# A change to a kernel

A Trainium2 kernel in Tile for eight cores. Each change is traced through the code before it is run; then its result is given, and at the end why.

## The inputs

From the reference program:

~~~python
kernel_name = 'mk_macaron_d1_jaxref_r8_0dc3fc'
~~~

The reference program's inputs, by name, type and shape, before any split over the cores:

~~~text
L0_attn_hidden_states: bfloat16 [16, 256, 128]
L0_attn_Wq: bfloat16 [128, 128]
L0_attn_Wk: bfloat16 [128, 128]
L0_attn_Wv: bfloat16 [128, 128]
L0_attn_Wo: bfloat16 [128, 128]
L0_ffn_gate_w: bfloat16 [8, 128]
L0_ffn_expert_bias: bfloat16 [8]
L0_ffn_w1: bfloat16 [8, 128, 352]
L0_ffn_w2: bfloat16 [8, 352, 128]
L0_ffn_w3: bfloat16 [8, 128, 352]
~~~

## The kernel

This version passes the check below.

~~~python
import numpy as np
import concourse.tile as tile
import concourse.bass as bass
from concourse import mybir
from concourse.masks import make_identity
from concourse.libnrt import PhysicalAddress, logical_to_physical_core_id
from concourse.kernels.custom_comms.operand import get_peer_info
BF = mybir.dt.bfloat16
F32 = mybir.dt.float32
I32 = mybir.dt.int32
ACTF = mybir.ActivationFunctionType
ALU = mybir.AluOpType
AX = mybir.AxisListType
ET = mybir.EngineType
NE, D, HID = 8, 128, 352
KC = (128, 128, 96)
EPS = 1e-5
LIMIT = 255.0 * 2 ** 16
LNEXP = "natural_log_exp_and_others"
def input_shard_spec():
    return {"L0_attn_hidden_states": (("core_a", "core_b", "hbm"), None, None)}
def constants():
    t = np.zeros((128, 39), np.float32)
    for p in range(128):
        t[p, (p % 32) // 8] = 1.0
        t[p, 4:12] = np.arange(8) - 100
        t[p, 12:20] = 8.0 ** np.arange(8)
        t[p, 20] = p if p < 8 else 0
        for e in range(8):
            t[p, 21 + e] = 1.0 if p < e else (-100.0 if p == e else 0.0)
        t[p, 29] = 1.0
        t[p, 38] = -LIMIT
        if p < 8:
            t[p, 30 + p] = p
    return t
def drive(main, side, every=1):
    for _ in main:
        for _ in range(every):
            next(side, None)
    for _ in side:
        pass
def kernel(tc, ins, outs):
    nc = tc.nc
    x_d = ins["L0_attn_hidden_states"]
    out = outs[0]
    V, S, G, T = nc.vector, nc.scalar, nc.gpsimd, nc.tensor
    tab_d = nc.inline_tensor(constants(), name="ctab")
    with tc.sbuf_pool(name="const", bufs=1) as cp, tc.sbuf_pool(name="work", bufs=1) as wp, \
            tc.psum_pool(name="ps", bufs=1, reuse_waits="tile") as pp_, \
            tc.manual_schedule(engines={ET.PE, ET.DVE, ET.Activation}):
        nbufs = {"S": 4, "a": 1, "m": 1, "o": 1, "y": 1}
        turn = [0]
        def bank(shape, dt, tags):
            turn[0] += 1
            tag = tags[turn[0] % len(tags)]
            return pp_.tile(shape, dt, name="ps_" + tag, tag=tag, bufs=nbufs[tag])
        S.preload_act_table_set(LNEXP)
        xb = cp.tile([128, 4, D], BF, name="xb")
        nc.sync.dma_start(out=xb[:].rearrange("p (b c) d -> p b c d", b=2),
                          in_=x_d.rearrange("b (p c) d -> p b c d", c=2))
        gate = cp.tile([8, D], BF, name="gate")
        nc.scalar.dma_start(out=gate[:], in_=ins["L0_ffn_gate_w"][:, :])
        tab = cp.tile([128, 39], F32, name="tab")
        nc.scalar.dma_start(out=tab[:], in_=tab_d[:, :])
        bias = cp.tile([128, NE], BF, name="bias")
        nc.scalar.dma_start(out=bias[:], in_=ins["L0_ffn_expert_bias"].rearrange("(o e) -> o e", o=1).to_broadcast([128, NE]))
        w1 = cp.tile([128, NE, HID], BF, name="w1")
        w3 = cp.tile([128, NE, HID], BF, name="w3")
        w2 = cp.tile([128, NE, 3, D], BF, name="w2")
        for lo, hi_ in ((0, 4), (4, 8)):
            for t, nm in ((w1, "L0_ffn_w1"), (w3, "L0_ffn_w3")):
                nc.sync.dma_start(out=t[:, lo:hi_, :], in_=ins[nm][lo:hi_, :, :].rearrange("e d h -> d e h"))
            nc.sync.dma_start(out=w2[:, lo:hi_, 0:2, :],
                              in_=ins["L0_ffn_w2"][lo:hi_, 0:256, :].rearrange("e (p k) d -> p e k d", k=2))
            nc.sync.dma_start(out=w2[0:96, lo:hi_, 2, :],
                              in_=ins["L0_ffn_w2"][lo:hi_, 256:352, :].rearrange("e p d -> p e d"))
        wqkvo = cp.tile([128, 4, D], BF, name="wqkvo")
        for i, nm in enumerate(("Wq", "Wk", "Wv", "Wo")):
            nc.sync.dma_start(out=wqkvo[:, i, :], in_=ins["L0_attn_" + nm][:, :])
        ident = cp.tile([128, 128], BF, name="ident")
        make_identity(nc, ident[:])
        epst = cp.tile([128, 1], F32, name="epst")
        G.memset(epst[:], EPS)
        cb = cp.tile([128, 39], BF, name="cb")
        G.tensor_copy(cb[:], tab[:])
        hmask = tab[:, 0:4]
        iota = tab[:, 4:12]
        pow8 = tab[:, 12:20]
        ecol = cb[:, 20:21]
        tri = cb[:, 21:29]
        ones = cb[:, 29:30]
        ediag = cb[:, 30:38]
        huge = cb[:, 38:39]
        zero = cp.tile([128, 512], BF, name="zero")
        G.memset(zero[:], 0.0)
        mhalf = cp.tile([128, 2], F32, name="mhalf")
        G.memset(mhalf[:], -0.5)
        Pm = cp.tile([128, 8], BF, name="Pm")
        us = cp.tile([128, 1], BF, name="us")
        w8 = cp.tile([128, 1], BF, name="w8")
        sT = cp.tile([128, 512], BF, name="sT")
        for t in (Pm, us, w8, sT):
            G.memset(t[:], 0.0)
        vaug = [cp.tile([128, 2, 16, 9], BF, name="vaug%d" % b) for b in range(2)]
        for b in range(2):
            G.memset(vaug[b][:, :, :, 8:9], 1.0)
        gT = cp.tile([128, 2, NE], BF, name="gT")
        gW = cp.tile([128, 2, NE], BF, name="gW")
        x1T = [wp.tile([128, 512], BF, name="x1T%d" % b) for b in range(2)]
        wT = cp.tile([128, 4, D], BF, name="wT")
        hiT = wp.tile([128, 512], BF, name="hiT")
        hb = [wp.tile([128, 512], BF, name="hb%d" % k) for k in range(3)]
        xs = [wp.tile([128, 512], BF, name="xs%d" % i) for i in range(2)]
        ez = wp.tile([128, 4, NE], F32, name="ez")
        mk = wp.tile([128, 4, NE], BF, name="mk")
        wgt = wp.tile([128, 4, NE], BF, name="wgt")
        x1 = [wp.tile([128, 2, D], F32, name="x1_%d" % b) for b in range(2)]
        x2 = [wp.tile([128, 2, D], F32, name="x2_%d" % b) for b in range(2)]
        kT = [wp.tile([128, 256], BF, name="kT%d" % b) for b in range(2)]
        qm = [wp.tile([128, 4, 256], BF, name="qm%d" % b) for b in range(2)]
        mine = [wp.tile([128, 2, D], BF, name="mine%d" % b) for b in range(2)]
        every = [wp.tile([128, 8, 256], BF, name="every%d" % b) for b in range(2)]
        for b in range(2):
            G.memset(every[b][:], 0.0)
        ofin = [None, None]
        unsafe = [None, None]
        idle_bank = [None]
        def warm(n):
            for _ in range(n if idle_bank[0] is not None else 0):
                T.matmul(idle_bank[0][:], lhsT=ident[:], rhs=zero[:], start=True, stop=True, skip_group_check=True)
        def copy(eng):
            return S.copy if eng is S else eng.tensor_copy
        def rsqrt_act(var, n, tag):
            r = wp.tile([128, n], F32, name="rstd", tag=tag + "rs")
            S.activation(r[:], var, ACTF.Ln, bias=epst[:])
            S.activation(r[:], r[:], ACTF.Exp, scale=-0.5)
            return r
        def rsqrt_pool(var, tag):
            r = wp.tile([128, 2], F32, name="rstd", tag=tag + "rs")
            G.tensor_scalar(r[:], var, EPS, None, op0=ALU.add)
            G.tensor_tensor(r[:], r[:], mhalf[:], op=ALU.pow)
            return r
        def ln_stats(x, n, tag):
            st = wp.tile([128, n, 6], F32, name="st", tag=tag + "st")
            mv = wp.tile([128, n, 2], F32, name="mv", tag=tag + "mv")
            for c in range(n):
                V.bn_stats(st[:, c, :], x[:, c, :])
            for c in range(n):
                V.bn_aggr(mv[:, c, :], st[:, c, :])
            return mv
        def gate_prep(tags):
            gs = cp.tile([8, 1], F32, name="gs")
            V.tensor_reduce(gs[:], gate[:], axis=AX.X, op=ALU.add)
            V.tensor_scalar(gs[:], gs[:], 1.0 / D, None, op0=ALU.mult)
            gh = cp.tile([8, 2, D], BF, name="gh")
            V.tensor_scalar(gh[:, 0, :], gate[:], gs[:], None, op0=ALU.subtract)
            V.scalar_tensor_tensor(gh[:, 1, :], gate[:], gs[:], gh[:, 0, :], op0=ALU.subtract, op1=ALU.subtract)
            pg = bank([128, 2, NE], BF, tags)
            for i in range(2):
                T.transpose(pg[:, i, :], gh[:, i, :], ident[0:8, 0:8])
            V.tensor_copy(gT[:], pg[:])
        def bc(t, n):
            return t.unsqueeze(2).to_broadcast([128, n, NE])
        def transposes(srcs, dst, tags, ev):
            pt = bank([128, len(srcs) * 128], BF, tags)
            for i, s in enumerate(srcs):
                T.transpose(pt[:, i * 128:(i + 1) * 128], s, ident[:])
            warm(2)
            copy(ev)(dst, pt[:])
        def select(rstd, c0, n, key):
            cs = slice(c0, c0 + n)
            sm = wp.tile([128, n], F32, name="sm", tag=key + "sm")
            V.tensor_reduce(sm[:], ez[:, cs, :], axis=AX.X, op=ALU.add)
            sel = wp.tile([128, n, NE], F32, name="sel", tag=key + "sel")
            for c in range(n):
                V.scalar_tensor_tensor(sel[:, c, :], bias[:], sm[:, c:c + 1], ez[:, c0 + c, :], op0=ALU.mult, op1=ALU.add)
            top = wp.tile([128, n, 8], F32, name="top", tag=key + "top")
            for c in range(n):
                V.max(top[:, c, :], sel[:, c, :])
            V.tensor_tensor(mk[:, cs, :], sel[:], top[:, :, 1:2].to_broadcast([128, n, NE]), op=ALU.is_ge)
            rr = wp.tile([128, n], F32, name="rr", tag=key + "rr")
            V.reciprocal(rr[:], sm[:])
            V.tensor_tensor(rr[:], rr[:], rstd[:], op=ALU.mult)
            return rr
        def weigh(rr, c0, n):
            for c in range(n):
                V.scalar_tensor_tensor(wgt[:, c0 + c, :], ez[:, c0 + c, :], rr[:, c:c + 1], mk[:, c0 + c, :],
                                       op0=ALU.mult, op1=ALU.mult)
        def listing(rr, c0, n, key, tags, ev, res):
            pc = bank([8, 1], F32, tags)
            for c in range(4):
                T.matmul(pc[:], lhsT=mk[:, c, :], rhs=ones, start=c == 0, stop=c == 3)
            warm(1)
            V.tensor_scalar(us[0:8, :], pc[:], 0.5, None, op0=ALU.is_gt)
            weigh(rr, c0, n)
            px = bank([8, 1], F32, tags)
            T.matmul(px[:], lhsT=tri, rhs=us[:], start=True, stop=True)
            ps = bank([8, 512], BF, tags)
            for c in range(4):
                T.transpose(ps[:, c * 128:(c + 1) * 128], wgt[:, c, :], ident[:])
            warm(1)
            junk = wp.tile([8, 8], F32, name="junk", tag=key + "junk")
            with nc.allow_low_precision(reason="powers of eight"):
                V.scalar_tensor_tensor(junk[:], iota[0:8, :], px[:], pow8[0:8, :],
                                       op0=ALU.is_equal, op1=ALU.mult, accum_out=w8[0:8, :])
            V.tensor_scalar(Pm[0:8, :], iota[0:8, :], px[:], None, op0=ALU.is_equal)
            copy(ev)(sT[0:8, :], ps[:])
            pl = bank([1, 65], F32, tags)
            for b in range(2 if unsafe[0] is not None else 0):
                T.matmul(pl[:, 32 * b + 1:32 * b + 33], lhsT=huge, rhs=unsafe[b][:], start=b == 0, stop=True,
                         skip_group_check=True)
            T.matmul(pl[:, 0:1], lhsT=w8[:], rhs=ecol, start=unsafe[0] is None, stop=True, skip_group_check=True)
            warm(1)
            li = wp.tile([1, 1], I32, name="li", tag=key + "li")
            if unsafe[0] is None:
                V.tensor_copy(li[:], pl[:, 0:1])
            else:
                V.tensor_reduce(li[:], pl[:], axis=AX.X, op=ALU.max)
            res.append(li)
        def first_router(res, tags):
            xT = wp.tile([128, 512], BF, name="xT")
            transposes([xb[:, c, :] for c in range(4)], xT[:], tags, S)
            mv = ln_stats(xb, 4, "r1")
            gate_prep(tags)
            rstd = rsqrt_act(mv[:, :, 1], 4, "r1")
            lg = bank([128, 4, NE], F32, tags)
            for c in range(4):
                for j in range(2):
                    T.matmul(lg[:, c, :], lhsT=xT[:, c * 128:(c + 1) * 128], rhs=gT[:, j, :], start=j == 0, stop=j == 1)
            warm(4)
            m = wp.tile([128, 4], F32, name="m", tag="r1m")
            V.tensor_reduce(m[:], lg[:], axis=AX.X, op=ALU.max)
            z = wp.tile([128, 4, NE], F32, name="z", tag="r1z")
            V.tensor_tensor(z[:], lg[:], bc(m[:], 4), op=ALU.subtract)
            V.tensor_tensor(z[:], z[:], bc(rstd[:], 4), op=ALU.mult)
            hi = wp.tile([128, 4, D], BF, name="hi", tag="r1hi")
            for c in range(4):
                V.tensor_scalar(hi[:, c, :], xb[:, c, :], mv[:, c, 0:1], None, op0=ALU.subtract)
            S.activation(ez[:], z[:], ACTF.Exp)
            S.preload_act_table(ACTF.Silu)
            transposes([hi[:, c, :] for c in range(4)], hiT[:], tags, S)
            listing(select(rstd, 0, 4, "r1"), 0, 4, "r1", tags, S, res)
        def gate_parts(b, tags):
            xh = wp.tile([128, 2, D], BF, name="xh", tag="xh", bufs=2)
            xl = wp.tile([128, 2, D], BF, name="xl", tag="xl", bufs=2)
            G.tensor_copy(xh[:], x1[b][:])
            G.tensor_tensor(xl[:], x1[b][:], xh[:], op=ALU.subtract)
            yield
            transposes([xh[:, 0, :], xh[:, 1, :], xl[:, 0, :], xl[:, 1, :]], x1T[b][:], tags, V)
        def gate_through_wo(tags):
            pg = bank([128, NE], F32, tags)
            for j in range(2):
                T.matmul(pg[:], lhsT=wqkvo[:, 3, :], rhs=gT[:, j, :], start=j == 0, stop=j == 1)
            V.tensor_copy(gW[:, 0, :], pg[:])
            V.tensor_tensor(gW[:, 1, :], pg[:], gW[:, 0, :], op=ALU.subtract)
        def second(b, tags, ev, res, then_silu, guard=True):
            key = "s%d" % b
            o = ofin[b]
            rl = wp.tile([128, 2, 16, 1], F32, name="rl", tag="rl", bufs=2)
            V.reciprocal(rl[:], o[:, :, :, 8:9])
            if guard:
                cl = wp.tile([128, 2, 16, 1], F32, name="cl", tag="cl")
                G.tensor_scalar(cl[:], rl[:], 1e-30, 1e20, op0=ALU.max, op1=ALU.min)
                G.tensor_tensor(cl[:], cl[:], rl[:], op=ALU.subtract)
                unsafe[b] = wp.tile([128, 32], BF, name="unsafe%d" % b)
                G.tensor_scalar(unsafe[b][:], cl[:].rearrange("p a h d -> p (a h d)"), 0.0, 1.0, op0=ALU.is_equal, op1=ALU.subtract)
            ao = wp.tile([128, 2, 16, 8], BF, name="ao", tag="ao", bufs=2)
            V.tensor_tensor(ao[:].rearrange("p a h d -> p (a h) d"), o[:].rearrange("p a h d -> p (a h) d")[:, :, 0:8],
                            rl[:].rearrange("p a h d -> p (a h) d").to_broadcast([128, 32, 8]), op=ALU.mult)
            yield
            aoT = wp.tile([128, 256], BF, name="aoT", tag="aoT", bufs=2)
            transposes([ao[:, sc, :, :].rearrange("p h d -> p (h d)") for sc in range(2)], aoT[:], tags, ev)
            yield
            py = bank([128, 2, D], F32, tags)
            for sc in range(2):
                T.matmul(py[:, sc, :], lhsT=aoT[:, sc * 128:(sc + 1) * 128], rhs=wT[:, 3, :], start=True, stop=True)
            lg = bank([128, 2, NE], F32, ["y" if guard else "S"])
            for c in range(2):
                xh, xl, at = (t[:, o_ + c * 128:o_ + (c + 1) * 128] for t, o_ in ((x1T[b], 0), (x1T[b], 256), (aoT, 0)))
                terms = [(xh, gT, 0), (xh, gT, 1), (xl, gT, 0), (at, gW, 0), (at, gW, 1)]
                for i, (l, g, j) in enumerate(terms):
                    T.matmul(lg[:, c, :], lhsT=l, rhs=g[:, j, :], start=i == 0, stop=i == 4)
            warm(4)
            V.tensor_tensor(x2[b][:], py[:], x1[b][:], op=ALU.add)
            mv = ln_stats(x2[b], 2, key)
            yield
            rstd = rsqrt_pool(mv[:, :, 1], key) if guard and not then_silu else rsqrt_act(mv[:, :, 1], 2, key)
            m = wp.tile([128, 2], F32, name="m", tag=key + "m")
            V.tensor_reduce(m[:], lg[:], axis=AX.X, op=ALU.max)
            z = wp.tile([128, 2, NE], F32, name="z", tag=key + "z")
            V.tensor_tensor(z[:], lg[:], bc(m[:], 2), op=ALU.subtract)
            hi = wp.tile([128, 2, D], BF, name="hi", tag=key + "hi")
            if then_silu:
                V.tensor_tensor(z[:], z[:], bc(rstd[:], 2), op=ALU.mult)
            for c in range(2):
                V.tensor_scalar(hi[:, c, :], x2[b][:, c, :], mv[:, c, 0:1], None, op0=ALU.subtract)
            if not then_silu:
                yield
                V.tensor_tensor(z[:], z[:], bc(rstd[:], 2), op=ALU.mult)
                yield
            S.activation(ez[:, 2 * b:2 * b + 2, :], z[:], ACTF.Exp)
            if then_silu:
                S.preload_act_table(ACTF.Silu)
            pt = bank([128, 256], BF, tags)
            for c in range(2):
                T.transpose(pt[:, c * 128:(c + 1) * 128], hi[:, c, :], ident[:])
            warm(4)
            yield
            rr = select(rstd, 2 * b, 2, key)
            if then_silu:
                copy(ev)(hiT[:, b * 256:(b + 1) * 256], pt[:])
                listing(rr, 2, 2, key, tags, S, res)
            else:
                yield
                copy(ev)(hiT[:, b * 256:(b + 1) * 256], pt[:])
                weigh(rr, 0, 2)
        why = "expert numbers and their count, made on chip from one-hot rows"
        def ffn(li, tags, yout, otherwise=None):
            pick = Pm if li is not None else ident
            def scaled(i):
                sb = bank([128, 512], F32, tags)
                T.matmul(sb[:], lhsT=pick[:, i:i + 1].to_broadcast([128, 128]), rhs=sT[:], start=True, stop=True)
                if i:
                    sc = wp.tile([128, 512], BF, name="sc", tag="sc", bufs=2)
                    S.copy(sc[:], sb[:])
                    return sc
                return sb
            def scale(i, sb):
                V.tensor_tensor(xs[i % 2][:], hiT[:], sb[:], op=ALU.mult)
            scale(0, scaled(0))
            if li is not None:
                W = nc.values_load(li[0:1, 0:1], engines=[ET.PE, ET.DVE, ET.Activation], min_val=0, max_val=2 ** 31 - 1,
                                   skip_runtime_bounds_check_because=why)
                ids = [(W >> (3 * i)) & 7 for i in range(8)]
                yout.append(bank([128, 4, D], F32, ["y"]))
            else:
                ids = list(range(8))
            y = yout[0]
            def mm2(e, k, first):
                M = KC[k]
                for c in range(4):
                    T.matmul(y[:, c, :], lhsT=hb[k][0:M, c * 128:(c + 1) * 128],
                             rhs=w2[0:M, bass.ds(e, 1), k, :].rearrange("p o d -> p (o d)"),
                             start=first and k == 0 and c == 0, stop=True, skip_group_check=True)
            def block(i):
                sb = None
                for k in range(3):
                    M = KC[k]
                    pair = tuple(bank([128, 512], F32, tags) for _ in range(2))
                    for dst, w in zip(pair, (w1, w3)):
                        wk = w[:, bass.ds(ids[i], 1), k:256:2] if k < 2 else w[:, bass.ds(ids[i], 1), 256:352]
                        T.matmul(dst[0:M, :], lhsT=wk.rearrange("p o d -> p (o d)"), rhs=xs[i % 2][:], start=True, stop=True)
                    sl = wp.tile([128, 512], BF, name="sl", tag="sl", bufs=3)
                    S.activation(sl[0:M, :], pair[0][0:M, :], ACTF.Silu)
                    if k == 0 and i < 7:
                        sb = scaled(i + 1)
                    if i > 0:
                        mm2(ids[i - 1], k, i == 1)
                    if k == 1 and i < 7:
                        scale(i + 1, sb)
                    V.tensor_tensor(hb[k][0:M, :], sl[0:M, :], pair[1][0:M, :], op=ALU.mult)
                    yield
            def deep(i):
                with tc.If(W > 8 ** i - 1, preferred_fallthrough_block=False) as c:
                    for _ in block(i):
                        pass
                    if i < 7:
                        deep(i + 1)
                    else:
                        for k in range(3):
                            mm2(ids[7], k, False)
                        if otherwise is not None:
                            with tc.If(W > int(LIMIT) - 1, preferred_fallthrough_block=False):
                                otherwise()
                with c.Else():
                    for k in range(3):
                        mm2(ids[i - 1], k, False)
            yield
            yield from block(0)
            yield from block(1)
            yield from block(2)
            if li is not None:
                deep(3)
            else:
                for i in range(3, 8):
                    yield from block(i)
                for k in range(3):
                    mm2(7, k, False)
        def prep(b, y, tags, idle):
            V.scalar_tensor_tensor(x1[b][:], y[:, 2 * b:2 * b + 2, :], 0.5, xb[:, 2 * b:2 * b + 2, :], op0=ALU.mult, op1=ALU.add)
            mv = ln_stats(x1[b], 2, "at%d" % b)
            yield
            rstd = rsqrt_act(mv[:, :, 1], 2, "at%d" % b) if idle else rsqrt_pool(mv[:, :, 1], "at%d" % b)
            yield
            xn = wp.tile([128, 2, D], BF, name="xn", tag="xn", bufs=2)
            for c in range(2):
                V.tensor_scalar(xn[:, c, :], x1[b][:, c, :], mv[:, c, 0:1], rstd[:, c:c + 1], op0=ALU.subtract, op1=ALU.mult)
            yield
            xnT = wp.tile([128, 256], BF, name="xnT", tag="xnT", bufs=2)
            transposes([xn[:, 0, :], xn[:, 1, :]], xnT[:], tags, S if idle else V)
            yield
            pq = bank([128, 256], F32, tags)
            pk = bank([128, 256], F32, tags)
            T.matmul(pq[:], lhsT=wT[:, 0, :], rhs=xnT[:], start=True, stop=True)
            T.matmul(pk[:], lhsT=wT[:, 1, :], rhs=xnT[:], start=True, stop=True)
            qT = wp.tile([128, 256], BF, name="qT", tag="qT", bufs=2)
            V.tensor_copy(qT[:], pq[:])
            copy(S if idle else V)(kT[b][:], pk[:])
            if not idle:
                yield
            for j in range(4):
                V.tensor_scalar(qm[b][:, j, :], qT[:], hmask[:, j:j + 1], None, op0=ALU.mult)
            yield
            pv = bank([128, 2, D], F32, tags)
            for c in range(2):
                T.matmul(pv[:, c, :], lhsT=xnT[:, c * 128:(c + 1) * 128], rhs=wT[:, 2, :], start=True, stop=True)
            V.tensor_copy(vaug[b][:, :, :, 0:8], pv[:].rearrange("p c (h d) -> p c h d", d=8))
        def attn():
            tiles = [(b, n, tci, gi) for b in range(2) for n in range(4) for tci in range(2) for gi in range(2)]
            sps, pts = {}, {}
            def score(t):
                b, n, tci, gi = tiles[t]
                g = n % 2 * 2 + gi
                r = slice(32 * g, 32 * g + 32)
                sps[t] = bank([128, 2, 256], F32, ["S"])
                T.matmul(sps[t][:], lhsT=kT[b][r, tci * 128: tci * 128 + 128],
                         rhs=qm[b][r, n // 2 * 2:n // 2 * 2 + 2, :], start=True, stop=True)
            def pv(b, n, q):
                gi, jj = q // 2, q % 2
                h = 4 * (n % 2 * 2 + gi) + 2 * (n // 2) + jj
                first = n == 0 and q == 0
                if first:
                    ofin[b] = bank([128, 2, 16, 9], F32, ["o"])
                o = ofin[b]
                for sc in range(2):
                    for tci in range(2):
                        T.matmul(o[:, sc, h, :], lhsT=pts[b, n, tci, gi][:, jj, sc * 128:(sc + 1) * 128],
                                 rhs=vaug[b][:, tci, h, :], start=first and sc == 0 and tci == 0,
                                 stop=tci == 1, skip_group_check=True)
            for t in range(4):
                score(t)
            yield
            for t in range(32):
                b, n, tci, gi = tiles[t]
                pe = wp.tile([128, 2, 256], BF, name="pe", tag="pe", bufs=12)
                S.activation(pe[:], sps[t][:], ACTF.Exp, scale=float(1 / np.sqrt(8)))
                pts[tiles[t]] = pe
                if t % 2:
                    for u in (t + 3, t + 4):
                        if u < 32:
                            score(u)
                    if t % 16 >= 4:
                        for u in (t - 5, t - 4):
                            pv(u // 16, u % 16 // 4, u % 4)
                if t == 15 or t == 31:
                    for u in range(t - 3, t + 1):
                        pv(b, 3, u % 4)
                yield
        def attn_with_max(b):
            ofin[b] = o = bank([128, 2, 16, 9], F32, ["o"])
            first = True
            for g in range(4):
                r = slice(32 * g, 32 * g + 32)
                for j in range(4):
                    for sc in range(2):
                        ss = slice(sc * 128, sc * 128 + 128)
                        s_ = bank([128, 256], F32, ["S"])
                        T.matmul(s_[:], lhsT=qm[b][r, j, ss], rhs=kT[b][r, :], start=True, stop=True)
                        top = wp.tile([128, 1], F32, name="rowmax", tag="rowmax", bufs=2)
                        V.tensor_reduce(top[:], s_[:], axis=AX.X, op=ALU.max)
                        V.tensor_scalar(top[:], top[:], -float(1 / np.sqrt(8)), None, op0=ALU.mult)
                        p_ = wp.tile([128, 256], BF, name="prow", tag="prow", bufs=2)
                        S.activation(p_[:], s_[:], ACTF.Exp, scale=float(1 / np.sqrt(8)), bias=top[:])
                        pT = wp.tile([128, 256], BF, name="pT", tag="pT", bufs=2)
                        transposes([p_[:, 0:128], p_[:, 128:256]], pT[:], ["m", "a"], V)
                        for tci in range(2):
                            T.matmul(o[:, sc, 4 * g + j, :], lhsT=pT[:, tci * 128:(tci + 1) * 128],
                                     rhs=vaug[b][:, tci, 4 * g + j, :], start=first, stop=tci == 1,
                                     skip_group_check=True)
                            first = False
        def chain(*gens):
            for g in gens:
                yield from g
        def step(g, n=1):
            for _ in range(n):
                next(g, None)
        wide = ["S", "S", "S", "S", "a", "m", "o"]
        busy = ["m", "a"]
        r1 = []
        idle_bank[0] = bank([128, 512], F32, ["y"])
        warm(2)
        first_router(r1, ["m", "o", "S"])
        idle_bank[0] = None
        ys = []
        f0 = ffn(r1[0], wide, ys)
        step(f0, 7)
        pw = bank([128, 512], BF, ["o"])
        for i in range(4):
            T.transpose(pw[:, i * 128:(i + 1) * 128], wqkvo[:, i, :], ident[:])
        S.copy(wT[:], pw[:])
        gate_through_wo(["m"])
        step(f0, 99)
        S.preload_act_table_set(LNEXP)
        at = attn()
        p0 = prep(0, ys[0], ["m", "o", "a"], True)
        p1 = chain(prep(1, ys[0], busy, False), gate_parts(1, busy))
        g0 = gate_parts(0, busy)
        r2 = []
        step(p0, 3)
        step(p1)
        step(p0, 2)
        step(at)
        s0 = second(0, busy, V, r2, False)
        side = {0: [p0, p1, g0], 1: [p1], 3: [p1], 5: [p1], 6: [p1], 8: [g0], 10: [p1], 11: [p1], 13: [p1],
                17: [s0], 19: [s0], 21: [s0], 22: [s0], 24: [s0], 27: [s0], 28: [s0], 30: [s0]}
        for t in range(32):
            for g in side.get(t, ()):
                step(g)
            step(at)
        ys, ys2 = [], []
        step(at, 99)
        step(s0, 99)
        idle_bank[0] = bank([128, 512], F32, ["S"])
        warm(2)
        s1 = second(1, ["m", "o", "a"], V, r2, True)
        step(s1, 99)
        idle_bank[0] = None
        def from_attention():
            S.preload_act_table_set(LNEXP)
            for b in range(2):
                attn_with_max(b)
                for _ in second(b, ["m", "a"], V, [], b == 1, False):
                    pass
            for _ in ffn(None, wide, ys2):
                pass
        f1 = ffn(r2[0], wide, ys2, from_attention)
        step(f1, 99)
        for b in range(2):
            V.scalar_tensor_tensor(mine[b][:], ys2[0][:, 2 * b:2 * b + 2, :], 0.5, x2[b][:], op0=ALU.mult, op1=ALU.add)
        ov = out.rearrange("(r b) (p c) d -> b r p c d", b=2, c=2)
        for b in range(2):
            (nc.sync, S)[b].dma_start(out=ov[b, 0], in_=mine[b][:])
        with tc.collective(replica_groups=[list(range(8))], shared_outs=[e[:] for e in every], sems=2) as cc:
            for arm in tc.SwitchCoreId([ET.Pool]):
                me = arm.logical % 8
                first = arm.logical - me
                chip = [PhysicalAddress.from_phys(logical_to_physical_core_id(first + r, arm.node_id_4),
                                                  node_id=arm.node_id_4) for r in range(8)]
                to = get_peer_info(chip[me], chip[0])
                for b in range(2 if me else 0):
                    cc.remote_dma(every[b][:, me, :], mine[b][:].rearrange("p c d -> p (c d)"), remote_sem=cc.sems[b],
                                  pid=chip[0].pnc, routing_id=chip[0].rid, dma_engine_mask=to.peer_dma_mask)
                if me == 0:
                    cc.wait_entry_barrier(synchronizes=[])
                    n = sum(bin(get_peer_info(c, chip[0]).peer_dma_mask).count("1") for c in chip[1:])
                    for b in range(2):
                        cc.wait_inc(cc.sems[b], n, acquire=[every[b][:]])
        for b in range(2):
            ev_ = every[b][:].rearrange("p r (c d) -> p r c d", c=2)
            for h, eng in enumerate((nc.sync, S)):
                lo, hi_ = ((1, 4), (4, 8))[h]
                eng.dma_start(out=ov[b, lo:hi_].rearrange("r p c d -> p r (c d)"),
                              in_=ev_[:, lo:hi_].rearrange("p r c d -> p r (c d)"))
~~~

## The check

Each version is built for the chip and then run in the instruction-level simulator with its race detector on. The run must end, and the outputs must be finite and agree with the reference within bounds. A version can fail by a data race, a semaphore race, a deadlock, NaN or inf, wrong values, a read of memory that it has not written, or a refusal by the build. The simulator fills memory that was never written with NaN and refuses most reads of bytes that still belong to an earlier tile. Tile gives a tile its slot at its first write; tiles of one tag take their slots in the order in which the code first writes them, while other ready work may be reordered; a deadlock over slots is found when the kernel is built.

## Change 1, to the kernel above

~~~diff
--- before.py
+++ after.py
@@ -107,6 +107,7 @@
         gT = cp.tile([128, 2, NE], BF, name="gT")
         gW = cp.tile([128, 2, NE], BF, name="gW")
         x1T = [wp.tile([128, 512], BF, name="x1T%d" % b) for b in range(2)]
+        wo = cp.tile([128, D], BF, name="wo")
         wT = cp.tile([128, 4, D], BF, name="wT")
         hiT = wp.tile([128, 512], BF, name="hiT")
         hb = [wp.tile([128, 512], BF, name="hb%d" % k) for k in range(3)]
@@ -127,7 +128,7 @@
         idle_bank = [None]
         def warm(n):
             for _ in range(n if idle_bank[0] is not None else 0):
-                T.matmul(idle_bank[0][:], lhsT=ident[:], rhs=zero[:], start=True, stop=True, skip_group_check=True)
+                T.matmul(idle_bank[0][:, 0:128], lhsT=ident[:], rhs=zero[:, 0:128], start=True, stop=True, skip_group_check=True)
         def copy(eng):
             return S.copy if eng is S else eng.tensor_copy
         def rsqrt_act(var, n, tag):
@@ -140,77 +141,86 @@
             G.tensor_scalar(r[:], var, EPS, None, op0=ALU.add)
             G.tensor_tensor(r[:], r[:], mhalf[:], op=ALU.pow)
             return r
-        def ln_stats(x, n, tag):
+        def ln_stats(x, n, tag, between=None):
             st = wp.tile([128, n, 6], F32, name="st", tag=tag + "st")
             mv = wp.tile([128, n, 2], F32, name="mv", tag=tag + "mv")
             for c in range(n):
                 V.bn_stats(st[:, c, :], x[:, c, :])
+            if between is not None:
+                between()
             for c in range(n):
                 V.bn_aggr(mv[:, c, :], st[:, c, :])
             return mv
-        def gate_prep(tags):
+        def gate_mean():
             gs = cp.tile([8, 1], F32, name="gs")
-            V.tensor_reduce(gs[:], gate[:], axis=AX.X, op=ALU.add)
-            V.tensor_scalar(gs[:], gs[:], 1.0 / D, None, op0=ALU.mult)
+            gj = cp.tile([8, D], F32, name="gj")
+            S.activation(gj[:], gate[:], ACTF.Identity, scale=1.0 / D, accum_out=gs[:])
+            return gs
+        def gate_prep(gs, tags):
             gh = cp.tile([8, 2, D], BF, name="gh")
             V.tensor_scalar(gh[:, 0, :], gate[:], gs[:], None, op0=ALU.subtract)
             V.scalar_tensor_tensor(gh[:, 1, :], gate[:], gs[:], gh[:, 0, :], op0=ALU.subtract, op1=ALU.subtract)
             pg = bank([128, 2, NE], BF, tags)
             for i in range(2):
                 T.transpose(pg[:, i, :], gh[:, i, :], ident[0:8, 0:8])
-            V.tensor_copy(gT[:], pg[:])
+            return pg
         def bc(t, n):
             return t.unsqueeze(2).to_broadcast([128, n, NE])
         def transposes(srcs, dst, tags, ev):
             pt = bank([128, len(srcs) * 128], BF, tags)
             for i, s in enumerate(srcs):
                 T.transpose(pt[:, i * 128:(i + 1) * 128], s, ident[:])
-            warm(2)
+            warm(3)
             copy(ev)(dst, pt[:])
         def select(rstd, c0, n, key):
             cs = slice(c0, c0 + n)
             sm = wp.tile([128, n], F32, name="sm", tag=key + "sm")
             V.tensor_reduce(sm[:], ez[:, cs, :], axis=AX.X, op=ALU.add)
             sel = wp.tile([128, n, NE], F32, name="sel", tag=key + "sel")
+            rr = wp.tile([128, n], F32, name="rr", tag=key + "rr")
+            V.reciprocal(rr[:], sm[:])
             for c in range(n):
                 V.scalar_tensor_tensor(sel[:, c, :], bias[:], sm[:, c:c + 1], ez[:, c0 + c, :], op0=ALU.mult, op1=ALU.add)
             top = wp.tile([128, n, 8], F32, name="top", tag=key + "top")
             for c in range(n):
                 V.max(top[:, c, :], sel[:, c, :])
             V.tensor_tensor(mk[:, cs, :], sel[:], top[:, :, 1:2].to_broadcast([128, n, NE]), op=ALU.is_ge)
-            rr = wp.tile([128, n], F32, name="rr", tag=key + "rr")
-            V.reciprocal(rr[:], sm[:])
             V.tensor_tensor(rr[:], rr[:], rstd[:], op=ALU.mult)
             return rr
         def weigh(rr, c0, n):
             for c in range(n):
                 V.scalar_tensor_tensor(wgt[:, c0 + c, :], ez[:, c0 + c, :], rr[:, c:c + 1], mk[:, c0 + c, :],
                                        op0=ALU.mult, op1=ALU.mult)
-        def listing(rr, c0, n, key, tags, ev, res):
+        def weights_out(c0, tags, ev):
+            ps = bank([8, 256], BF, tags)
+            for c in range(2):
+                T.transpose(ps[:, c * 128:(c + 1) * 128], wgt[:, c0 + c, :], ident[:])
+            copy(ev)(sT[0:8, c0 * 128:c0 * 128 + 256], ps[:])
+        def listing(rr, c0, n, key, tags, ev, res, after=None):
             pc = bank([8, 1], F32, tags)
             for c in range(4):
                 T.matmul(pc[:], lhsT=mk[:, c, :], rhs=ones, start=c == 0, stop=c == 3)
-            warm(1)
+            warm(2)
+            weigh(rr, c0, n)
             V.tensor_scalar(us[0:8, :], pc[:], 0.5, None, op0=ALU.is_gt)
-            weigh(rr, c0, n)
+            for c in range(c0, 4, 2):
+                weights_out(c, ["S"], ev)
             px = bank([8, 1], F32, tags)
             T.matmul(px[:], lhsT=tri, rhs=us[:], start=True, stop=True)
-            ps = bank([8, 512], BF, tags)
-            for c in range(4):
-                T.transpose(ps[:, c * 128:(c + 1) * 128], wgt[:, c, :], ident[:])
-            warm(1)
+            warm(2)
             junk = wp.tile([8, 8], F32, name="junk", tag=key + "junk")
             with nc.allow_low_precision(reason="powers of eight"):
                 V.scalar_tensor_tensor(junk[:], iota[0:8, :], px[:], pow8[0:8, :],
                                        op0=ALU.is_equal, op1=ALU.mult, accum_out=w8[0:8, :])
             V.tensor_scalar(Pm[0:8, :], iota[0:8, :], px[:], None, op0=ALU.is_equal)
-            copy(ev)(sT[0:8, :], ps[:])
+            if after is not None:
+                after()
             pl = bank([1, 65], F32, tags)
             for b in range(2 if unsafe[0] is not None else 0):
                 T.matmul(pl[:, 32 * b + 1:32 * b + 33], lhsT=huge, rhs=unsafe[b][:], start=b == 0, stop=True,
                          skip_group_check=True)
             T.matmul(pl[:, 0:1], lhsT=w8[:], rhs=ecol, start=unsafe[0] is None, stop=True, skip_group_check=True)
-            warm(1)
+            warm(2)
             li = wp.tile([1, 1], I32, name="li", tag=key + "li")
             if unsafe[0] is None:
                 V.tensor_copy(li[:], pl[:, 0:1])
@@ -218,28 +228,35 @@
                 V.tensor_reduce(li[:], pl[:], axis=AX.X, op=ALU.max)
             res.append(li)
         def first_router(res, tags):
+            gs = gate_mean()
             xT = wp.tile([128, 512], BF, name="xT")
             transposes([xb[:, c, :] for c in range(4)], xT[:], tags, S)
-            mv = ln_stats(xb, 4, "r1")
-            gate_prep(tags)
+            pgs = []
+            mv = ln_stats(xb, 4, "r1", lambda: pgs.append(gate_prep(gs, tags)))
+            V.tensor_copy(gT[:], pgs[0][:])
             rstd = rsqrt_act(mv[:, :, 1], 4, "r1")
+            warm(4)
             lg = bank([128, 4, NE], F32, tags)
             for c in range(4):
                 for j in range(2):
                     T.matmul(lg[:, c, :], lhsT=xT[:, c * 128:(c + 1) * 128], rhs=gT[:, j, :], start=j == 0, stop=j == 1)
-            warm(4)
+            warm(14)
             m = wp.tile([128, 4], F32, name="m", tag="r1m")
             V.tensor_reduce(m[:], lg[:], axis=AX.X, op=ALU.max)
             z = wp.tile([128, 4, NE], F32, name="z", tag="r1z")
             V.tensor_tensor(z[:], lg[:], bc(m[:], 4), op=ALU.subtract)
             V.tensor_tensor(z[:], z[:], bc(rstd[:], 4), op=ALU.mult)
-            hi = wp.tile([128, 4, D], BF, name="hi", tag="r1hi")
-            for c in range(4):
-                V.tensor_scalar(hi[:, c, :], xb[:, c, :], mv[:, c, 0:1], None, op0=ALU.subtract)
             S.activation(ez[:], z[:], ACTF.Exp)
             S.preload_act_table(ACTF.Silu)
-            transposes([hi[:, c, :] for c in range(4)], hiT[:], tags, S)
-            listing(select(rstd, 0, 4, "r1"), 0, 4, "r1", tags, S, res)
+            hi = wp.tile([128, 4, D], BF, name="hi", tag="r1hi")
+            def centre(cs):
+                for c in cs:
+                    V.tensor_scalar(hi[:, c, :], xb[:, c, :], mv[:, c, 0:1], None, op0=ALU.subtract)
+            centre((0, 1))
+            rr = select(rstd, 0, 4, "r1")
+            centre((2, 3))
+            listing(rr, 0, 4, "r1", tags, S, res,
+                    lambda: transposes([hi[:, c, :] for c in range(4)], hiT[:], tags, S))
         def gate_parts(b, tags):
             xh = wp.tile([128, 2, D], BF, name="xh", tag="xh", bufs=2)
             xl = wp.tile([128, 2, D], BF, name="xl", tag="xl", bufs=2)
@@ -247,26 +264,33 @@
             G.tensor_tensor(xl[:], x1[b][:], xh[:], op=ALU.subtract)
             yield
             transposes([xh[:, 0, :], xh[:, 1, :], xl[:, 0, :], xl[:, 1, :]], x1T[b][:], tags, V)
+        def reorder_wo():
+            for n in range(4):
+                c = 64 * (n % 2) + 16 * (n // 2)
+                G.tensor_copy(wo[:, 32 * n:32 * n + 32].rearrange("p (g c) -> p g c", g=2),
+                              wqkvo[:, 3, c:c + 64].rearrange("p (g c) -> p g c", g=2)[:, :, 0:16] if c + 64 <= D else
+                              wqkvo[:, 3, 64:128].rearrange("p (g c) -> p g c", g=2)[:, :, 16:32])
         def gate_through_wo(tags):
             pg = bank([128, NE], F32, tags)
             for j in range(2):
-                T.matmul(pg[:], lhsT=wqkvo[:, 3, :], rhs=gT[:, j, :], start=j == 0, stop=j == 1)
+                T.matmul(pg[:], lhsT=wo[:], rhs=gT[:, j, :], start=j == 0, stop=j == 1)
             V.tensor_copy(gW[:, 0, :], pg[:])
             V.tensor_tensor(gW[:, 1, :], pg[:], gW[:, 0, :], op=ALU.subtract)
         def second(b, tags, ev, res, then_silu, guard=True):
             key = "s%d" % b
             o = ofin[b]
             rl = wp.tile([128, 2, 16, 1], F32, name="rl", tag="rl", bufs=2)
-            V.reciprocal(rl[:], o[:, :, :, 8:9])
+            ao = wp.tile([128, 2, 16, 8], BF, name="ao", tag="ao", bufs=2)
+            for hs in (slice(0, 12), slice(12, 16)):
+                V.reciprocal(rl[:, :, hs, :], o[:, :, hs, 8:9])
+                w_ = hs.stop - hs.start
+                V.tensor_tensor(ao[:, :, hs, :], o[:, :, hs, 0:8], rl[:, :, hs, :].to_broadcast([128, 2, w_, 8]), op=ALU.mult)
             if guard:
                 cl = wp.tile([128, 2, 16, 1], F32, name="cl", tag="cl")
                 G.tensor_scalar(cl[:], rl[:], 1e-30, 1e20, op0=ALU.max, op1=ALU.min)
                 G.tensor_tensor(cl[:], cl[:], rl[:], op=ALU.subtract)
                 unsafe[b] = wp.tile([128, 32], BF, name="unsafe%d" % b)
                 G.tensor_scalar(unsafe[b][:], cl[:].rearrange("p a h d -> p (a h d)"), 0.0, 1.0, op0=ALU.is_equal, op1=ALU.subtract)
-            ao = wp.tile([128, 2, 16, 8], BF, name="ao", tag="ao", bufs=2)
-            V.tensor_tensor(ao[:].rearrange("p a h d -> p (a h) d"), o[:].rearrange("p a h d -> p (a h) d")[:, :, 0:8],
-                            rl[:].rearrange("p a h d -> p (a h) d").to_broadcast([128, 32, 8]), op=ALU.mult)
             yield
             aoT = wp.tile([128, 256], BF, name="aoT", tag="aoT", bufs=2)
             transposes([ao[:, sc, :, :].rearrange("p h d -> p (h d)") for sc in range(2)], aoT[:], tags, ev)
@@ -280,7 +304,7 @@
                 terms = [(xh, gT, 0), (xh, gT, 1), (xl, gT, 0), (at, gW, 0), (at, gW, 1)]
                 for i, (l, g, j) in enumerate(terms):
                     T.matmul(lg[:, c, :], lhsT=l, rhs=g[:, j, :], start=i == 0, stop=i == 4)
-            warm(4)
+            warm(15)
             V.tensor_tensor(x2[b][:], py[:], x1[b][:], op=ALU.add)
             mv = ln_stats(x2[b], 2, key)
             yield
@@ -304,16 +328,17 @@
             pt = bank([128, 256], BF, tags)
             for c in range(2):
                 T.transpose(pt[:, c * 128:(c + 1) * 128], hi[:, c, :], ident[:])
-            warm(4)
+            warm(6)
             yield
             rr = select(rstd, 2 * b, 2, key)
             if then_silu:
-                copy(ev)(hiT[:, b * 256:(b + 1) * 256], pt[:])
-                listing(rr, 2, 2, key, tags, S, res)
+                listing(rr, 2, 2, key, tags, S, res, lambda: copy(ev)(hiT[:, b * 256:(b + 1) * 256], pt[:]))
             else:
                 yield
                 copy(ev)(hiT[:, b * 256:(b + 1) * 256], pt[:])
                 weigh(rr, 0, 2)
+                yield
+                weights_out(0, tags, V)
         why = "expert numbers and their count, made on chip from one-hot rows"
         def ffn(li, tags, yout, otherwise=None):
             pick = Pm if li is not None else ident
@@ -325,8 +350,10 @@
                     S.copy(sc[:], sb[:])
                     return sc
                 return sb
+            halves = (slice(0, 256), slice(256, 512))
             def scale(i, sb):
-                V.tensor_tensor(xs[i % 2][:], hiT[:], sb[:], op=ALU.mult)
+                for r in (halves if i == 0 else (slice(0, 512),)):
+                    V.tensor_tensor(xs[i % 2][:, r], hiT[:, r], sb[:, r], op=ALU.mult)
             scale(0, scaled(0))
             if li is not None:
                 W = nc.values_load(li[0:1, 0:1], engines=[ET.PE, ET.DVE, ET.Activation], min_val=0, max_val=2 ** 31 - 1,
@@ -347,9 +374,10 @@
                 for k in range(3):
                     M = KC[k]
                     pair = tuple(bank([128, 512], F32, tags) for _ in range(2))
-                    for dst, w in zip(pair, (w1, w3)):
-                        wk = w[:, bass.ds(ids[i], 1), k:256:2] if k < 2 else w[:, bass.ds(ids[i], 1), 256:352]
-                        T.matmul(dst[0:M, :], lhsT=wk.rearrange("p o d -> p (o d)"), rhs=xs[i % 2][:], start=True, stop=True)
+                    for r in (halves if i == k == 0 else (slice(0, 512),)):
+                        for dst, w in zip(pair, (w1, w3)):
+                            wk = w[:, bass.ds(ids[i], 1), k:256:2] if k < 2 else w[:, bass.ds(ids[i], 1), 256:352]
+                            T.matmul(dst[0:M, r], lhsT=wk.rearrange("p o d -> p (o d)"), rhs=xs[i % 2][:, r], start=True, stop=True)
                     sl = wp.tile([128, 512], BF, name="sl", tag="sl", bufs=3)
                     S.activation(sl[0:M, :], pair[0][0:M, :], ACTF.Silu)
                     if k == 0 and i < 7:
@@ -434,7 +462,7 @@
                 o = ofin[b]
                 for sc in range(2):
                     for tci in range(2):
-                        T.matmul(o[:, sc, h, :], lhsT=pts[b, n, tci, gi][:, jj, sc * 128:(sc + 1) * 128],
+                        T.matmul(o[:, sc, 4 * n + q, :], lhsT=pts[b, n, tci, gi][:, jj, sc * 128:(sc + 1) * 128],
                                  rhs=vaug[b][:, tci, h, :], start=first and sc == 0 and tci == 0,
                                  stop=tci == 1, skip_group_check=True)
             for t in range(4):
@@ -473,8 +501,9 @@
                         S.activation(p_[:], s_[:], ACTF.Exp, scale=float(1 / np.sqrt(8)), bias=top[:])
                         pT = wp.tile([128, 256], BF, name="pT", tag="pT", bufs=2)
                         transposes([p_[:, 0:128], p_[:, 128:256]], pT[:], ["m", "a"], V)
+                        at_ = 8 * (j // 2) + 4 * (g // 2) + 2 * (g % 2) + j % 2
                         for tci in range(2):
-                            T.matmul(o[:, sc, 4 * g + j, :], lhsT=pT[:, tci * 128:(tci + 1) * 128],
+                            T.matmul(o[:, sc, at_, :], lhsT=pT[:, tci * 128:(tci + 1) * 128],
                                      rhs=vaug[b][:, tci, 4 * g + j, :], start=first, stop=tci == 1,
                                      skip_group_check=True)
                             first = False
@@ -488,15 +517,16 @@
         busy = ["m", "a"]
         r1 = []
         idle_bank[0] = bank([128, 512], F32, ["y"])
-        warm(2)
+        warm(8)
         first_router(r1, ["m", "o", "S"])
         idle_bank[0] = None
         ys = []
         f0 = ffn(r1[0], wide, ys)
         step(f0, 7)
+        reorder_wo()
         pw = bank([128, 512], BF, ["o"])
         for i in range(4):
-            T.transpose(pw[:, i * 128:(i + 1) * 128], wqkvo[:, i, :], ident[:])
+            T.transpose(pw[:, i * 128:(i + 1) * 128], wqkvo[:, i, :] if i < 3 else wo[:], ident[:])
         S.copy(wT[:], pw[:])
         gate_through_wo(["m"])
         step(f0, 99)
@@ -512,7 +542,7 @@
         step(at)
         s0 = second(0, busy, V, r2, False)
         side = {0: [p0, p1, g0], 1: [p1], 3: [p1], 5: [p1], 6: [p1], 8: [g0], 10: [p1], 11: [p1], 13: [p1],
-                17: [s0], 19: [s0], 21: [s0], 22: [s0], 24: [s0], 27: [s0], 28: [s0], 30: [s0]}
+                17: [s0], 19: [s0], 21: [s0], 22: [s0], 24: [s0], 26: [s0], 27: [s0], 29: [s0], 31: [s0]}
         for t in range(32):
             for g in side.get(t, ()):
                 step(g)
@@ -521,7 +551,7 @@
         step(at, 99)
         step(s0, 99)
         idle_bank[0] = bank([128, 512], F32, ["S"])
-        warm(2)
+        warm(4)
         s1 = second(1, ["m", "o", "a"], V, r2, True)
         step(s1, 99)
         idle_bank[0] = None
~~~

### Trace

1. The hunks, in order.
 - New SBUF tile `wo` (256 bytes per partition), and `warm` narrowed to 128 columns.
 - `ln_stats` gains `between`. The gate mean moves to ScalarE with `accum_out=gs[:]` and scratch `gj`. `gate_prep` now returns its PSUM bank.
 - `select` takes the reciprocal earlier. `listing` sends weights out through new `weights_out` banks of tag S, and the `hiT` copy moves into `after`.
 - `first_router` is reordered around `centre`.
 - `reorder_wo` is new, and `gate_through_wo`, `wT` and the head slots of `o` follow it.
 - `second` splits the normalisation at head 12. The `hiT` copy of the `then_silu` branch goes into `after`, and the other branch gains one yield and `weights_out`.
 - `ffn` works on halves for block 0. `side` gets nine `s0` entries. Warm counts change.

2. Does the head permutation agree with `wo`? Writer: slot `4 * n + q` holds head `4 * (n % 2 * 2 + gi) + 2 * (n // 2) + jj`.
 - n=0 gives heads 0,1,4,5, columns 0-15 and 32-47. `reorder_wo` has c=0 and takes 0-15 and 32-47.
 - n=1 gives heads 8,9,12,13. c=64 takes 64-79 and 96-111.
 - n=2 gives heads 2,3,6,7. c=16 takes 16-31 and 48-63.
 - n=3 gives heads 10,11,14,15. c=80 takes the else arm, 80-95 and 112-127.
 - The fallback's `at_` with g=3, j=3 is 8+4+2+1=15, and head 15 is n=3, q=3, slot 15.
 All agree. `reorder_wo()` is written before the transpose and `gate_through_wo`, so `wo` has a writer before both reads, and its operands are SBUF on GpSimd.

3. Is the gate mean sound? `gs` is the sum of gate/128 over 128 columns, the same mean as before. ScalarE has an accumulator output and takes fp32 output, and the Trainium skill's ScalarE page gives `func(scale * in + bias)`. `gj` and `gs` are written on partitions 0-7, and only those are read. Closed.

4. Split reads of `o`: hs 0:12 and 12:16 cover all 16 heads. Each `tensor_tensor` has three free dims, (2, 12, 8) and then (2, 4, 8), and one PSUM input `o`, with `rl` in SBUF. Both halves are read in s0's first step at t=17. `ofin[1]` takes tag "o" at t=21 (u=16), after those reads.

5. Does `s0` end in time? Its yields are after `ao`, `aoT`, the statistics, the centring, the `z` product, `pt`, `select`, and `weigh`: eight, so nine calls. `side` holds 17,19,21,22,24,26,27,29,31, nine entries. `weights_out(0, tags, V)` fills `sT[0:8, 0:256]`, and the later listing with c0=2 runs `range(2, 4, 2)` = {2} and fills 256:512. Every column of `sT` has its writer.

6. PSUM slots in `first_router`, tags `["m", "o", "S"]`. The idle bank makes turn 1.
 - `xT`'s transposes: turn 2, S. `pg`: turn 3, m. `lg`: turn 4, o.
 - `pc`: turn 5, S. The two `weights_out` banks: turns 6 and 7, S. `px`: turn 8, S.
 - The `hi` transposes: turn 9, m. `pl`: turn 10, o.
 S has four slots. `px` is the fifth S tile and takes the slot of `xT`'s bank, copied long before. m is free after `V.tensor_copy(gT[:], pgs[0][:])`, and o is free after the `z` subtraction. This call has no cycle.

7. The same question for `s1 = second(1, ["m", "o", "a"], V, r2, True)`. Here `pt = bank([128, 256], BF, tags)` is made at some turn T, and its reader has moved: `lambda: copy(ev)(hiT[...], pt[:])`, run as `after` inside `listing`. Counting the banks between:
 - `select`: none. `warm(6)`: only the idle bank, no new turn.
 - `pc`: T+1.
 - `weights_out(2, ["S"], ev)`: one call to `bank`, T+2, tag S, but it still advances `turn`.
 - `px`: T+3.
 The tag list has length 3, so `tags[(T+3) % 3]` equals `tags[T % 3]`. `px` therefore has `pt`'s tag whatever T is, and `nbufs` gives m, o and a one buffer each.

8. Is `pt` released before `px`'s first write? `px` is first written by `T.matmul(px[:], lhsT=tri, rhs=us[:], ...)`. `pt` is last read by the DVE copy in `after()`, which the code places after the two DVE instructions that read `px`: the `scalar_tensor_tensor` into `junk` and the `tensor_scalar` into `Pm`. Thus:
 - the PE matmul into `px` needs the slot, which needs the DVE copy of `pt`;
 - that copy stands behind the `junk` instruction on DVE;
 - `junk` needs the `px` matmul.
 Could the scheduler move the copy ahead? The kernel opens `tc.manual_schedule(engines={ET.PE, ET.DVE, ET.Activation})`, which lists both engines of the cycle, so their order is the code's order. The Trainium skill's VectorE and PSUM pages also make the VectorE queue strict FIFO, so the copy cannot overtake in hardware. Before the change, `copy(ev)(hiT..., pt[:])` stood ahead of `listing`, which released the slot; that order is gone.

9. Does another caller show the same cycle? In `from_attention` the tags are `["m", "a"]`. `pt` at T, `pc` at T+1, S at T+2, `px` at T+3, which has the parity of `pc`, whose read by `us` comes earlier. `pl` at T+4 has `pt`'s tag, but follows `after()`. No cycle there. In `s0` the `hiT` copy precedes `weights_out`, so that path is free as well.

10. Remaining places: the halves in `ffn` write `dst[0:M, 0:256]` and `dst[0:M, 256:512]`, each with `start=True`. Nothing accumulates across the halves, so the second clearing of bits loses no sum. In a block the live banks besides `y` are the pair and `sb`, three consecutive turns of a seven-entry list, so they differ in slot.

11. Weighing: permutation, mean, `sT` coverage and the other banks hold. The `s1` listing has a closed cycle over one PSUM slot, independent of turn parity and of data, found when slots are assigned at build. The forecast is a deadlock before any value is computed.

Verdict before the run: it deadlocks (chance of passing: 4 in 100).

### Result

The version deadlocked.

~~~text
concourse.bass_interp.DeadlockException: Deadlock detected!
Tile ps_m_1238 (needed by I-1239, InstMatmult from kernel.py::209) is waiting for a slot of tag 'm' of pool 'ps' (bufs=1); all of that tag's slots are held by ps_m_1203.
If the tiles on a line above must be live at the same time, raise bufs= for their tag or give some of them another tag.
Core 0, ins I-1240, InstMatmult from kernel.py::131 deadlocked waiting for instruction I-1239, InstMatmult from kernel.py::209 to start in instruction I-1240
Core 0, ins I-1241, InstMatmult from kernel.py::131 deadlocked waiting for instruction I-1240, InstMatmult from kernel.py::131 to start in instruction I-1241
Core 0, ins I-1243, InstTensorScalarPtr from kernel.py::213 deadlocked waiting for instruction I-1239, InstMatmult from kernel.py::209 to complete in instruction I-1243
Core 0, ins I-1244, InstTensorScalarPtr from kernel.py::215 deadlocked waiting for instruction I-1243, InstTensorScalarPtr from kernel.py::213 to start in instruction I-1244
Core 0, ins I-1245, InstTensorCopy from kernel.py::335 deadlocked waiting for instruction I-1244, InstTensorScalarPtr from kernel.py::215 to start in instruction I-1245
Core 0, ins I-1247, InstMatmult from kernel.py::220 deadlocked waiting for instruction I-1241, InstMatmult from kernel.py::131 to start in instruction I-1247
Core 0, ins I-1248, InstMatmult from kernel.py::220 deadlocked waiting for instruction I-1247, InstMatmult from kernel.py::220 to start in instruction I-1248
Core 0, ins I-1249, InstMatmult from kernel.py::222 deadlocked waiting for instruction I-1243, InstTensorScalarPtr from kernel.py::213 to complete in instruction I-1249
Core 0, ins I-1249, InstMatmult from kernel.py::222 deadlocked waiting for instruction I-1248, InstMatmult from kernel.py::220 to start in instruction I-1249
Core 0, ins I-1249, InstMatmult from kernel.py::222 deadlocked waiting for inst
~~~

## Trying a fix

Steps 7 and 8 name this cycle. ps_m_1238 is `px` (line 209, I-1239) and ps_m_1203 is likely `pt`. I-1243 and I-1244 read `px`, and I-1245 (line 335) is the late copy. The message is cut. `pt` needs a slot outside `tags`.

~~~diff
--- before.py
+++ after.py
@@ -326,5 +326,5 @@
             if then_silu:
                 S.preload_act_table(ACTF.Silu)
-            pt = bank([128, 256], BF, tags)
+            pt = bank([128, 256], BF, ["S"] if then_silu else tags)
             for c in range(2):
                 T.transpose(pt[:, c * 128:(c + 1) * 128], hi[:, c, :], ident[:])
~~~

`px` no longer shares a tag with `pt`, so the copy can stay in `after`. In `s1` tag S then holds the idle bank, `pt` and the `weights_out` bank, three of four slots; the fallback has `lg` in place of the idle bank. The call still advances `turn`, so other tags stay put, and in `s1` `pl` meets only `pc`, already read. PSUM does not grow. What remains is a fault in the parts that the deadlock hid, such as values after the head reordering. Chance of passing: 88 in 100.

The patched version passed the check.

The pass confirms that moving `pt` off the shared tag removes the cycle; the patched version was not run on a chip. The patch cures the fault and keeps the late `hiT` copy, giving up one of the four S buffers while `pt` lives. Naming tag S for `px` would likely serve too, but no run tried it. The pass does not test the fallback's values by themselves, and "likely `pt`" is borne out by the printed code.

## Why change 1 failed

A tile of a one-buffer tag can be written only after the last use of the tile that holds the buffer, and under `tc.manual_schedule` the code's order on PE and DVE is kept; the build's message applies the first rule. Before the change the tile on `pt`'s tag was `ps`, three turns later as well, but the `hiT` copy stood before `listing` and freed the buffer first.

On a chip. The build stops while the instructions are being ordered, so no program exists and nothing reaches a chip.

The trace in hindsight. Steps 7 and 8 decided it: the turn that `weights_out` consumes while naming tag S, and the moved read of `pt`.

The citation in step 8, "VectorE and PSUM pages also make the VectorE queue strict FIFO", is loose but holds. The Trainium skill's PSUM page says strict FIFO, and its DVE page on scalar operands and state across instructions calls that queue one in-order queue. The cycle rests on the manual schedule anyway.

The turns of step 6, the nine calls of step 5 and the head slots of step 2 recount correctly. The first result settles that the scheduler did not pull the copy forward, and the patched version passes with the copy still in `after`.

To carry over. When a change moves the last read of a PSUM tile later, or adds a `bank` call that advances a shared turn counter, recount which later tile lands on the same one-buffer tag and check that its first write does not precede that read in the fixed order.
